# A change to a kernel

A Trainium2 kernel in raw Bass. Each change is traced through the code before it is run; then its result is given, and at the end why.

## The inputs

From the reference program:

~~~python
kernel_name = 'mk_cond_resid_d2_seqx_r4_969e3c'
~~~

The reference program's inputs, by name, type and shape:

~~~text
x: float32 [2, 1024, 256]
fside_Bx8_0: float32 [2, 8]
condB_sharedgateprob: float32 [2]
itok_B_0_2: int32 [2]
L0_cond_Wg: float32 [8, 256, 1024]
L0_cond_Wu: float32 [8, 256, 1024]
L0_cond_Wd: float32 [8, 1024, 256]
L0_cond_Sg: float32 [256, 1024]
L0_cond_Su: float32 [256, 1024]
L0_cond_Sd: float32 [1024, 256]
L1_cond_W1: float32 [256, 64]
L1_cond_b1: float32 [64]
L1_cond_v: float32 [64]
~~~

## The kernel

This version passes the check below. Parts that the changes do not touch are left out, as marked.

~~~python
import itertools
from contextlib import ExitStack
from math import prod
import concourse.bass as bass
from concourse import mybir
F32 = mybir.dt.float32
F32R = mybir.dt.float32r
I32 = mybir.dt.int32
ALU = mybir.AluOpType
ACT = mybir.ActivationFunctionType
AX_X = mybir.AxisListType.X
P = 128
# ... lines 13 to 16 left out
NP = 7
def cond_resid_kernel(nc, x, fside, shared_gate, prompt_type, Wg, Wu, Wd, Sg, Su, Sd, W1, b1, v, out):
    B, S, D = x.shape
    E, _, F = Wg.shape
    A = W1.shape[1]
    KD = D // P
    NT = S // BANK
# ... lines 24 to 26 left out
    PAIR = 2
    LAG = 2
    HB = LAG + 1
    WR = 3
    DR = 3
    DN = 8
    RAWS = 2
# ... lines 34 to 42 left out
    NU = len(uses)
# ... lines 44 to 50 left out
    round_at = {n - WR: n for n in range(WR, NU)}
    x_dram = x.rearrange("b (h j p) d -> b h p j d", p=P, j=PIECE)
    out_dram = out.rearrange("b (h j p) d -> b h p j d", p=P, j=PIECE)
    with ExitStack() as ctx:
# ... lines 55 to 86 left out
        w0_parts = place("w0_parts", [P, 2, NP - 2, P], F32R, l1_at[1])
# ... lines 88 to 95 left out
        raw = place("raw", [P, RAWS, 8, PAIR * P], F32, work_at)
# ... lines 97 to 134 left out
        zero = sb("zero", [P, 1])
        warm = sb("warm", [P, 1])
        ident = sb("ident", [P, P])
        before = sb("before", [P, P])
        after = sb("after", [P, P])
# ... lines 140 to 211 left out
        wq_kept = nc.dram_tensor("wq_kept", [NU, P, 2, NP, P], F32, kind="Internal").ap()
# ... lines 213 to 216 left out
        e_ps = bank("e_ps")
        v_both = banks("v_both", 2)
# ... lines 219 to 230 left out
        xT_done = sem("xT_done")
        xT_copied = sem("xT_copied")
        xT_own = sem("xT_own")
        s_done = [sem(f"s_done{b}") for b in range(B)]
        w0_stored = sem("w0_stored")
        xs_hi_done = [sem(f"xs_hi_done{b}") for b in range(B)]
        xs_split = [sem(f"xs_split{b}") for b in range(B)]
        staged_g = [sem(f"staged_g{s}") for s in range(RAWS)]
        staged_u = [sem(f"staged_u{s}") for s in range(RAWS)]
# ... lines 240 to 246 left out
        t_step = sem("t_step")
        gu0_hi_done = sem("gu0_hi_done")
        gu0_split = sem("gu0_split")
# ... lines 250 to 258 left out
        p_done = {q: sem(f"p{q}_done") for q in range(1, NP + 1)}
        seeded = sem("seeded")
# ... lines 261 to 351 left out
        X1 = [g_ps, v_ps[1], g_ps, e_ps]
        COL = e_ps[:, 0:NJ]
        ROW = [ps[:, 0:P] for ps in (g_ps, acc[0][NT - 1])]
        BLK = [ps[:, 0:NJ] for ps in (e_ps, v_ps[0])]
        MAXB = [[e_ps, e_ps], [acc[d][NT - 1] for d in range(KD)]]
# ... lines 357 to 370 left out
        LAST = [[g_ps[:], v_ps[0]], [acc[0][1], e_ps[:]]]
        ATT = [[e_ps[:]], [acc[1][1][:, 0:BANK // 2], acc[1][0][:, 0:BANK // 2]]]
# ... lines 373 to 382 left out
        def home(q, p):
            return c_hi[q][p % len(c_hi[q])][:], c_lo[q][p % len(c_lo[q])][:]
        CONST_STEPS = 6 + 6 + 12 + 4 + 6 + 6 + 2 + B * (6 + 6 + 3)
        SQ = {5: 0, 7: 1, 6: 2, 3: 3}
        X1_AT = 20
# ... lines 388 to 393 stand in the diff
            return s_tmp[SQ[q]][:]
        def x_source(b, q):
            if q in SQ:
                return sum_of(b, q)
            t, k = BLOCK[q]
# ... lines 399 to 402 left out
        def load_w(queue, m, w, tiles, rows, sem):
            e, f = uses[m * PAIR]
            n = len(tiles)
            s, at, cols = m % RAWS, tiles[0] * P, slice((f + tiles[0]) * P, (f + tiles[0] + n) * P)
            queue.dma_start(raw[:, s, rows, at:at + n * P],
                            w[e % E][:, cols].rearrange("(k p) f -> p k f", p=P)).then_inc(sem, 16)
        def load_gu(queue, m):
            g, u = (Wg, Wu) if uses[m * PAIR][0] < E else ([Sg], [Su])
            load_w(queue, m, g, range(PAIR), slice(1, 3), staged_g[m % RAWS])
            load_w(queue, m, u, range(PAIR), slice(0, 4, 3), staged_u[m % RAWS])
        MOVES = list(itertools.product(range(KD), range(P // CUT), range(P // CUT)))
        def move_x1(queue, b, n):
            k, a, c = MOVES[n]
            cols = slice(k * P + a * CUT, k * P + (a + 1) * CUT)
# ... lines 417 to 425 left out
        def load_x_cut(queue, k, a):
            rows = slice(a * CUT, (a + 1) * CUT)
# ... lines 428 to 430 left out
        def _(sp):
# ... lines 432 to 434 left out
            load_w(sp, 0, Wg, (1,), slice(1, 3), staged_g[0])
            load_w(sp, 0, Wu, (1,), slice(0, 4, 3), staged_u[0])
            for i in range(NJ // PIECE):
                sp.wait_ge(x_loaded[i], 16)
            load_gu(sp, 1)
            sp.dma_start(probs[:], fside.unsqueeze(0).broadcast_to([P, B, E])).then_inc(gates_loaded, 16)
            sp.dma_start(sg[:], shared_gate.unsqueeze(0).broadcast_to([P, B])).then_inc(gates_loaded, 16)
            load_d(sp, 0)
            load_d(sp, 1)
            sp.dma_start(ptype_i[:], prompt_type.unsqueeze(0).broadcast_to([P, B])).then_inc(l1_loaded, 16)
            sp.dma_start(W1_sb[:], W1.rearrange("(k p) a -> p k a", p=P)).then_inc(l1_loaded, 16)
            for t in range(NT):
                sp.dma_start(b1_sb[t * A:(t + 1) * A, :], b1.unsqueeze(1)).then_inc(l1_loaded, 16)
                sp.dma_start(v_sb[t * A:(t + 1) * A, t:t + 1], v.unsqueeze(1)).then_inc(l1_loaded, 16)
# ... lines 449 to 452 left out
                sp.dma_start(wd_kept[k], wd[:, k % DR].bitcast(F32)).then_inc(wd_stored[k % DR], 16)
            for n in range(NU):
                m = n // PAIR + RAWS
                if n == 0:
                    sp.wait_ge(gu0_split, 1)
# ... lines 458 to 470 stand in the diff
                        load_x_cut(sp, k, n - 4)
                if n % PAIR == 0 and n // PAIR >= KEEP:
                    keep_d(n // PAIR - KEEP)
            def fetch_d(p):
                k = SP0 + p
# ... lines 476 to 482 left out
            for n in range(NU):
# ... lines 484 to 489 left out
                if n == 0:
                    sp.wait_ge(w0_stored, 16)
                sp.dma_start(wq[:, i % WR].bitcast(F32), wq_kept[n]).then_inc(wq_fetched[i % WR], 16)
# ... lines 493 to 508 left out
        def _(pool):
# ... lines 510 to 515 left out
            def t_made(ins):
                t_steps[0] += 1
                ins.then_inc(t_step, 1)
                pool.wait_ge(t_step, t_steps[0])
            nc.gpsimd.memset(zero[:], 0.0).then_inc(ones_ready, 1)
# ... lines 521 to 524 left out
            def split(src, hi, lo, n, hi_done, hi_count, lo_done):
                nc.gpsimd.tensor_tensor(hi, src, zero[:, 0:1].unsqueeze(2).broadcast_to([P, n, P]),
                                        ALU.add).then_inc(hi_done, 1)
                pool.wait_ge(hi_done, hi_count)
                nc.gpsimd.tensor_tensor(lo, src, hi.bitcast(F32), ALU.subtract).then_inc(lo_done, 1)
            def combine(s, cols):
                w = raw[:, s, :, cols]
                n = cols.stop - cols.start
                t_made(nc.gpsimd.tensor_tensor(w[:, 4:6, :], w[:, 1:4:2, :],
                                               w[:, 0:1, :].broadcast_to([P, 2, n]), ALU.subtract))
                t_made(nc.gpsimd.tensor_tensor(w[:, 6, :], w[:, 3, :], w[:, 4, :], ALU.add))
                t_made(nc.gpsimd.tensor_tensor(w[:, 7, :], w[:, 2, :], w[:, 6, :], ALU.subtract))
            def split_d(n):
                if n == 0:
                    pool.wait_ge(staged_d[0], 16)
                own = slice(n * KD, (n + 1) * KD)
                hi, lo = wd[:, 0, 0, own, :], wd[:, 0, 1, own, :]
                nc.gpsimd.tensor_tensor(hi, raw_d[0][:, own, :], zero[:, 0:1].unsqueeze(2).broadcast_to([P, KD, P]),
                                        ALU.add).then_inc(d_hi_done, 1)
                pool.wait_ge(d_hi_done, n + 1)
                nc.gpsimd.tensor_tensor(lo, raw_d[0][:, own, :], hi.bitcast(F32), ALU.subtract).then_inc(d_split, 1)
            def rest_d(k):
                own = slice(0, PAIR * KD)
                pool.wait_ge(d_hi_done, PAIR + k)
                nc.gpsimd.tensor_tensor(wd[:, k % DR, 1, own, :], raw_d[k % RAWD][:, own, :],
                                        wd[:, k % DR, 0, own, :].bitcast(F32), ALU.subtract).then_inc(d_split, PAIR)
            td_steps = [0]
            def sums_d(k):
# ... lines 553 to 557 left out
                td_made(nc.gpsimd.tensor_tensor(w[:, 4:6, :], w[:, 1:4:2, :], w[:, 0:2, :], ALU.subtract))
                td_made(nc.gpsimd.tensor_tensor(w[:, 6, :], w[:, 3, :], w[:, 4, :], ALU.subtract))
                td_made(nc.gpsimd.tensor_tensor(w[:, 7, :], w[:, 2, :], w[:, 6, :], ALU.subtract))
            def rest_td(k):
                pool.wait_ge(td_hi_done, k + 1)
# ... lines 563 to 583 stand in the diff
                                                  pattern=[[sign, P]], channel_multiplier=-sign))
                const(nc.gpsimd.iota(lane_i[:], pattern=[[0, 1]], base=0, channel_multiplier=1))
                const(nc.gpsimd.iota(to_i[:], pattern=[[1, NJ]], base=0, channel_multiplier=0))
                const(nc.gpsimd.tensor_copy(lane[:], lane_i[:]))
                const(nc.gpsimd.tensor_copy(to[:], to_i[:]))
            def lanes():
                for at in LANES[1:]:
                    const(nc.gpsimd.tensor_scalar(lane[at:at + LANE, :], lane[at:at + LANE, :], -float(at), None, ALU.add))
# ... lines 592 to 594 left out
            def lane_parts():
                for k in range(3):
                    const(nc.gpsimd.tensor_tensor(lane[:], lane[:], lane_at[:, k:k + 1], ALU.subtract))
            def lane_signs():
                const(nc.gpsimd.tensor_scalar(first_lane[:], lane_at[:, 0:1], -1.0 / NJ, 1.0, ALU.mult, ALU.add))
                for low, sign, k in ((low_sum, sum_sign, 0), (low_carry, carry_sign, 1)):
                    const(nc.gpsimd.tensor_scalar(low[:], lane_at[:, k:k + 1], lane_at[:, k + 1:k + 2], 1.0 / NJ,
                                                  ALU.subtract, ALU.mult))
                    const(nc.gpsimd.tensor_scalar(sign[:], low[:], -2.0, 1.0, ALU.mult, ALU.add))
# ... lines 604 to 612 left out
            def flags():
# ... lines 614 to 617 left out
                const(nc.gpsimd.tensor_scalar(w_before[:], is_post[:], -1.0, 1.0, ALU.mult, ALU.add))
                const(nc.gpsimd.tensor_scalar(w_after[:], is_pre[:], -1.0, 1.0, ALU.mult, ALU.add))
                const(nc.gpsimd.tensor_tensor(w_self[:], is_pre[:], is_post[:], ALU.add))
            def biases():
                for flag, w in ((f_before, w_before), (f_after, w_after), (f_self, w_self)):
                    const(nc.gpsimd.tensor_scalar(flag[:], w[:], 1.0, -NEG_INF, ALU.subtract, ALU.mult))
                const(nc.gpsimd.tensor_tensor(cnt_slope[:], w_before[:], w_after[:], ALU.subtract))
                const(nc.gpsimd.tensor_scalar(cnt_rest[:], w_after[:], float(S - 1), None, ALU.mult))
                const(nc.gpsimd.tensor_tensor(cnt_rest[:], cnt_rest[:], w_self[:], ALU.add))
            def mask_of(b):
                one = slice(b, b + 1)
                const(nc.gpsimd.tensor_scalar(cnt[:, b, :], pos[:], cnt_slope[:, one], cnt_rest[:, one],
                                              ALU.mult, ALU.add))
                const(nc.gpsimd.tensor_scalar(mask[:, b, :], ident[:], w_self[:, one], None, ALU.mult))
                const(nc.gpsimd.tensor_scalar(mask_part[:], before[:], w_before[:, one], None, ALU.mult))
                const(nc.gpsimd.tensor_tensor(mask[:, b, :], mask[:, b, :], mask_part[:], ALU.add))
            def mask_after(b):
                const(nc.gpsimd.tensor_scalar(mask_part[:], after[:], w_after[:, b:b + 1], None, ALU.mult))
                const(nc.gpsimd.tensor_tensor(mask[:, b, :], mask[:, b, :], mask_part[:], ALU.add))
            def block_masks(b):
                one = slice(b, b + 1)
                for m, one_way, other_way in ((blk_mask, blk_before, blk_after), (blk_mask_to, blk_after, blk_before)):
                    const(nc.gpsimd.tensor_scalar(m[:, b, :], one_way[:], w_before[:, one], None, ALU.mult))
                    const(nc.gpsimd.tensor_scalar(blk_part[:], other_way[:], w_after[:, one], None, ALU.mult))
                    const(nc.gpsimd.tensor_tensor(m[:, b, :], m[:, b, :], blk_part[:], ALU.add))
            def mask_ends(b):
                for m in (mask[:, b, :], blk_mask[:, b, :], blk_mask_to[:, b, :]):
                    const(nc.gpsimd.tensor_scalar(m, m, 1.0, -NEG_INF, ALU.subtract, ALU.mult))
            def wide_mask():
                const(nc.gpsimd.tensor_copy(ident_r[:], ident[:]))
                const(nc.gpsimd.tensor_tensor(mask_wide[:], mask[:, 1, :].unsqueeze(1).broadcast_to([P, BANK // P, P]),
                                              zero[:, 0:1].unsqueeze(2).broadcast_to([P, BANK // P, P]), ALU.add))
            def make_gates():
                pool.wait_ge(gates_loaded, 2 * 16)
                nc.gpsimd.tensor_scalar(sg_rest[:], sg[:], -1.0, 1.0, ALU.mult, ALU.add).then_inc(gate_step, 1)
                nc.gpsimd.tensor_copy(gates[:, :, E:NEXP], sg[:].unsqueeze(2)).then_inc(gate_step, 1)
# ... lines 654 to 668 stand in the diff
                if n % PAIR == 0:
                    if k >= 1:
                        rest_d(k)
                    if k >= 1:
                        rest_td(k - 1)
# ... lines 674 to 680 left out
            def rest_carry(b, n):
                half = slice(n * BANK, (n + 1) * BANK)
                pool.wait_ge(carry_exp, b * NJ + (n + 1) * BANK // P)
                nc.gpsimd.tensor_tensor(carry_low[b][:], carry[b][:, half], low_carry[:, 0:1].broadcast_to([P, BANK]),
# ... lines 685 to 687 left out
                nc.gpsimd.tensor_tensor(carry_r[b][:, half], carry_low[b][:], carry_r[b][:, half].bitcast(F32),
                                        ALU.add).then_inc(carry_done, 1)
            def sums_h(p):
# ... lines 691 to 696 left out
                nc.gpsimd.tensor_tensor(s3[:], a_own[:], a21[p % 2][:], ALU.subtract).then_inc(sum_made["s3"], 1)
                pool.wait_ge(sum_made["s3"], p + 1)
                pool.wait_ge(h_done[1], i + 2)
                nc.gpsimd.tensor_tensor(a21[p % 2][:], a21[p % 2][:], a_own[:], ALU.add).then_inc(sum_made["s1"], 1)
                pool.wait_ge(c_split["s3"], p + 1)
                nc.gpsimd.tensor_tensor(s3[:], a_own[:], s3[:], ALU.subtract).then_inc(sum_made["s2"], 1)
# ... lines 703 to 705 left out
                nc.gpsimd.tensor_tensor(a12[:], a12[:], s3[:], ALU.subtract).then_inc(sum_made["s4"], 1)
            def join():
                joins = [0]
                def joined_to(d, t, src):
                    dst = xT[:, 1, d, t * BANK:(t + 1) * BANK]
                    joins[0] += 1
                    nc.gpsimd.tensor_tensor(dst, dst, src, ALU.add).then_inc(joined, 1)
# ... lines 713 to 720 left out
            def split_x1(n, part):
                two = slice(n * JB, (n + 1) * JB)
                if part == 0:
                    nc.gpsimd.tensor_tensor(x1_hi[:, two, :], x1[0][:, two, :],
                                            zero[:, 0:1].unsqueeze(2).broadcast_to([P, JB, XA]),
                                            ALU.add).then_inc(x1_rounded, 1)
                else:
                    pool.wait_ge(x1_rounded, n + 1 - NB // 2)
                    nc.gpsimd.tensor_tensor(x1_lo[:, two, :], x1[0][:, two, :], x1_hi[:, two, :].bitcast(F32),
                                            ALU.subtract).then_inc(x1_split, 1)
# ... lines 731 to 780 left out
            rows = slice(0, 2 * LANE)
            nc.gpsimd.tensor_tensor(pick[:], blk_pick[rows, :].unsqueeze(2).broadcast_to([2 * LANE, NJ, P]),
                                    zero[rows, 0:1].unsqueeze(2).broadcast_to([2 * LANE, NJ, P]),
                                    ALU.add).then_inc(pick_made, 1)
            half = slice(NJ // 2, NJ)
            pool.wait_ge(prob_hi_done, 1)
            pool.wait_ge(dve_l1, DVE_L1["ediag", 1])
            nc.gpsimd.tensor_tensor(prob_lo[:, half, :], probT[0][:, half, :], prob_hi[:, half, :].bitcast(F32),
                                    ALU.subtract).then_inc(prob_split, 1)
# ... lines 790 to 795 left out
            two = slice(blocks.start, blocks.stop)
            nc.gpsimd.tensor_tensor(x2[:, b, two, :], x2[:, b, two, :], x1[b][:, two, 0:D], ALU.add).then_inc(x1_added, 1)
        @block.scalar
        def _(act):
            load_x(act, 1)
            load_w(act, 0, Wg, (0,), slice(1, 3), first_g)
            load_w(act, 0, Wu, (0,), slice(0, 4, 3), first_u)
            act.wait_ge(ones_ready, 2)
            nc.scalar.activation(warm[:], zero[:], ACT.Silu).then_inc(warm_done, 1)
            def copy_xT(b, *blocks):
                for t, k in blocks:
                    act.wait_ge(xT_done, (b * NT + t) * KD + k + 1)
                    nc.scalar.activation(xT[:, b, k, t * BANK:(t + 1) * BANK], acc[k][t][:],
                                         ACT.Copy).then_inc(xT_copied, 1)
            def round_x(b, q):
                if (b, q) == (1, ROUNDED[1][0]):
                    act.wait_ge(w0_stored, 16)
                if q in SQ:
                    act.wait_ge(s_done[b], SQ[q] + 1)
                elif b == 0:
                    act.wait_ge(xT_done, BLOCK[q][0] * KD + BLOCK[q][1] + 1)
                else:
# ... lines 818 to 824 stand in the diff
                    act.wait_ge(p_done[3], n - WR + 1)
                    act.wait_ge(wq_stored[n % WR], n // WR * 16)
                s, j = n // PAIR % RAWS, n % PAIR
                part = slice(2 if n == 1 else 0, NP)
                nc.scalar.activation(weights(n)[0][:, part, :], raw[:, s, 1 + part.start:8, j * P:(j + 1) * P],
                                     ACT.Copy).then_inc(gu_hi_done, 1)
            def round_d(k):
# ... lines 832 to 835 left out
                own = slice(0, PAIR * KD)
# ... lines 837 to 840 left out
                                     ACT.Copy).then_inc(td_hi_done, 1)
            def seed(i):
                act.wait_ge(p_done[1], i + 1)
                if i >= NU + 2:
                    act.wait_ge(h_done[0], i - 1)
                elif i >= 2:
                    act.wait_ge(h_split[0], i - 1)
                elif i == 1:
                    act.wait_ge(xs_split[0], ROUNDED[0].index(5) + 1)
                nc.scalar.activation(v_ps[i % 2][:], g_ps[:], ACT.Copy).then_inc(seeded, 1)
            def gate_first(i):
                act.wait_ge(p_done[2], i + 1)
                if i >= 2:
                    act.wait_ge(h_done[0], i - 1)
                nc.scalar.activation(silu0[:, i % 2, :], g_ps[:], ACT.Silu).then_inc(silu0_done, 1)
            def keep_p7(i):
                act.wait_ge(p_done[7], i + 1)
                if i > 1:
                    act.wait_ge(up1_done, i - 1)
                nc.scalar.activation(p7_sb[:], e_ps[:], ACT.Copy).then_inc(p7_copied, 1)
            def keep_v(i):
                act.wait_ge(p_done[6], i + 1)
                if i > 1:
                    act.wait_ge(gate1_done, i - 1)
                nc.scalar.activation(v_part[:], v_ps[i % 2][:], ACT.Copy).then_inc(v_copied, 1)
            def gate_second(i):
                if i == 0:
                    act.wait_ge(p_done[4], 1)
                else:
                    act.wait_ge(gate1_done, i)
                    act.wait_ge(h_done[1], i)
                nc.scalar.activation(silu1[:], gate1[:] if i else e_ps[:], ACT.Silu).then_inc(silu1_done, 1)
            def round_h(t, i):
                act.wait_ge(h_done[t], i + 1)
                if i >= HB:
                    act.wait_ge(down_done[t], i - HB + 1)
                nc.scalar.activation(h_hi[t][:, i % HB, :], h_of(t, i), ACT.Copy).then_inc(h_hi_done[t], 1)
# ... lines 878 to 912 left out
            def copy_col(b):
                act.wait_ge(col_done, b + 1)
                nc.scalar.activation(score_col[:, b, :].rearrange("p (n j) -> p n j", j=NJ),
                                     COL.unsqueeze(1).broadcast_to([P, P // NJ, NJ]), ACT.Copy).then_inc(col_ready, 1)
# ... lines 917 to 949 left out
            def round_carry(b, n):
                half = slice(n * BANK, (n + 1) * BANK)
# ... lines 952 to 955 left out
            def exp_probs(b, blocks):
                act.wait_ge(col_ready, b + 1)
                for j in blocks:
                    n, at = j * P // BANK, slice(j * P % BANK, j * P % BANK + P)
# ... lines 960 to 977 left out
            round_x(0, 1)
            round_x(0, 2)
            act.wait_ge(xT_done, KD + 1)
            nc.scalar.activation(X21[0], acc[0][1][:], ACT.Copy).then_inc(xs_hi_done[0], 1)
            act.wait_ge(xs_split[0], 1)
            copy_xT(0, BLOCK[1])
            round_x(0, 4)
            act.wait_ge(staged_g[0], 16)
            nc.scalar.activation(weights(1)[0][:, 0:2, :], raw[:, 0, 1:3, P:PAIR * P], ACT.Copy).then_inc(gu1_hi_done, 1)
            act.wait_ge(xs_split[0], 2)
            copy_xT(0, BLOCK[2])
            gate_first(0)
            round_x(0, 5)
            act.wait_ge(xs_split[0], ROUNDED[0].index(4) + 1)
# ... lines 992 to 1030 stand in the diff
                    round_c("s1", p - 1)
                    round_c("s2", p - 1)
                seed(i + 1)
                gate_second(i)
                first_bank(L1_STEP.get(i))
                if p:
                    round_c("s4", p - 1)
                gate_first(i + 1)
                if p == SPS:
                    round_c("s3", p)
                keep_p7(i + 1)
                round_c("a11", p)
                keep_v(i + 1)
                second_bank(L1_STEP.get(i))
            def odd(i, p):
                if p < SPS:
                    round_c("s3", p)
                if i + 1 < NG:
                    seed(i + 1)
# ... lines 1050 to 1052 left out
                gate_second(i)
                if i + 1 < NG:
                    gate_first(i + 1)
                round_c("a22", p)
                if i + 1 < NG:
                    keep_p7(i + 1)
                round_c("a12", p)
                if i + 1 < NG:
                    keep_v(i + 1)
# ... lines 1062 to 1095 left out
        def _(dve):
# ... lines 1097 to 1099 left out
            def combine_x(b, q):
                a11, a12, a21, a22 = (half_of(b, t, k) for t in range(NT) for k in range(KD))
                if b:
                    dve.wait_ge(xs_split[0], len(ROUNDED[0]))
                    dve.wait_ge(x_turned, KD * NT)
                dst = sum_of(b, q)
                if q == 5:
                    ins = nc.vector.scalar_tensor_tensor(out=dst, in0=a22 if b else acc[1][1][:], scalar=-1.0, in1=a21,
                                                         op0=ALU.mult, op1=ALU.subtract)
                elif q == 7:
                    ins = nc.vector.tensor_tensor(dst, a11, a21 if b else acc[0][1][:], ALU.subtract)
                elif q == 6:
                    dve.wait_ge(s_done[b], SQ[5] + 1)
                    ins = nc.vector.scalar_tensor_tensor(out=dst, in0=sum_of(b, 5), scalar=-1.0, in1=a11,
                                                         op0=ALU.mult, op1=ALU.subtract)
                else:
                    dve.wait_ge(s_done[b], SQ[6] + 1)
                    ins = nc.vector.tensor_tensor(dst, a12, sum_of(b, 6), ALU.subtract)
                ins.then_inc(s_done[b], 1)
            def turn_x(k, t):
                half = slice(t * BANK, (t + 1) * BANK)
                dve.wait_ge(x_cut_loaded[k], P // CUT * 16)
                nc.vector.transpose(xT[:, 1, k, half], x_cut[:, k, half]).then_inc(x_turned, 1)
            def rest_x(b, q):
                dve.wait_ge(xs_hi_done[b], ROUNDED[b].index(q) + 1)
                nc.vector.tensor_tensor(xs_lo[b][:, XQ[q], :], x_source(b, q),
                                        xs_hi[b][:, XQ[q], :].bitcast(F32), ALU.subtract).then_inc(xs_split[b], 1)
            def rest_w(n):
                dve.wait_ge(gu_hi_done, n)
                hi, lo = weights(n)
                s, j = n // PAIR % RAWS, n % PAIR
                part = slice(2 if n == 1 else 0, NP)
                nc.vector.tensor_tensor(lo[:, part, :], raw[:, s, 1 + part.start:8, j * P:(j + 1) * P],
                                        hi[:, part, :].bitcast(F32), ALU.subtract).then_inc(gu_split, 1)
            rest_x(0, 1)
            rest_x(0, 2)
            dve.wait_ge(xs_hi_done[0], ROUNDED[0].index(0) + 1)
            nc.vector.tensor_copy(half_of(0, 1, 0), acc[0][1][:]).then_inc(xT_own, 1)
            nc.vector.tensor_tensor(X21[1], acc[0][1][:], X21[0].bitcast(F32), ALU.subtract).then_inc(xs_split[0], 1)
            dve.wait_ge(xs_hi_done[0], ROUNDED[0].index(4) + 1)
            dve.wait_ge(xT_own, 1)
            combine_x(0, 5)
            rest_x(0, 4)
            dve.wait_ge(gu1_hi_done, 1)
            nc.vector.tensor_tensor(weights(1)[1][:, 0:2, :], raw[:, 0, 1:3, P:PAIR * P],
                                    weights(1)[0][:, 0:2, :].bitcast(F32), ALU.subtract).then_inc(gu1_split, 1)
            dve.wait_ge(xT_copied, COPIED.index(1) + 1)
            dve.wait_ge(xs_split[0], ROUNDED[0].index(0) + 1)
            combine_x(0, 7)
            rest_x(0, 5)
# ... lines 1150 to 1158 stand in the diff
            REST_X1 = {X1_AT + 9 + 2 * k: (q,) for k, q in enumerate(ROUNDED[1])}
            def gate_of(i):
                b, n = groups[i][:2]
                e = uses[n][0]
                return gates[:, b, e:e + 1]
            def second_gate(i):
                dve.wait_ge(p_done[4], i + 1)
                dve.wait_ge(v_copied, i)
                if i:
                    dve.wait_ge(silu1_done, i)
                nc.vector.tensor_tensor(gate1[:], e_ps[:], v_part[:], ALU.add).then_inc(gate1_done, 1)
            def second_up(i):
                dve.wait_ge(p_done[5], i + 1)
                dve.wait_ge(p7_copied, i)
                if 1 <= i <= PAIR:
                    dve.wait_ge(h_done[1], i)
                nc.vector.tensor_tensor(up1[:], v_ps[i % 2][:], p7_sb[:], ALU.add).then_inc(up1_done, 1)
            def hidden_second(i):
                dve.wait_ge(silu1_done, i + 1)
                if i:
                    dve.wait_ge(up1_done, i)
                else:
                    dve.wait_ge(p_done[3], 1)
                if i >= NU:
                    r, p = i - NU, (i - NU) // PAIR
                    if i == NU:
                        dve.wait_ge(gu_split, NU - 1)
                        dve.wait_ge(gu0_split, 3)
                        dve.wait_ge(d_split, NU)
                        dve.wait_ge(td_split, NU // PAIR)
                    if r % PAIR == 0:
                        dst = a21[p % 2]
                        if p >= 2:
                            dve.wait_ge(c_split["s1"], p - 1)
                    else:
                        dst = a_own
                        dve.wait_ge(c_split["a11"], p + 1)
                        if p < SPS:
                            dve.wait_ge(sum_made["s3"], p + 1)
                else:
                    dst = h1
                    if i:
                        dve.wait_ge(h_split[1], i)
                    else:
                        dve.wait_ge(gate_step, 3)
                nc.vector.scalar_tensor_tensor(out=dst[:], in0=silu1[:], scalar=gate_of(i), in1=up1[:] if i else UP0_BANK[:],
                                               op0=ALU.mult, op1=ALU.mult).then_inc(h_done[1], 1)
            def hidden_first(i):
                if i == 0:
                    dve.wait_ge(gate_step, 3)
                dve.wait_ge(silu0_done, i + 1)
                dve.wait_ge(p_done[3] if i else p_done[6], i + 1)
                if i < NU:
                    dst = v_ps[i % 2][:]
                else:
                    r, p = i - NU, (i - NU) // PAIR
                    if r % PAIR == 0:
                        dst = a_own[:]
                        if p:
                            dve.wait_ge(c_split["a22"], p)
                            dve.wait_ge(sum_made["s2"], p)
                    else:
                        dst = a12[:]
                        if p:
                            dve.wait_ge(c_split["s4"], p)
                nc.vector.scalar_tensor_tensor(out=dst, in0=silu0[:, i % 2, :], scalar=gate_of(i),
                                               in1=v_ps[i % 2][:], op0=ALU.mult, op1=ALU.mult).then_inc(h_done[0], 1)
            def rest_c(q, p):
# ... lines 1227 to 1230 left out
                nc.vector.tensor_tensor(lo, src[:], hi.bitcast(F32), ALU.subtract).then_inc(c_split[q], 1)
            def empty(i):
# ... lines 1233 to 1239 left out
                nc.vector.tensor_tensor(dst, TURN, dst, ALU.add).then_inc(emptied, 1)
            def rest_h(t, i):
                dve.wait_ge(h_hi_done[t], i + 1)
                nc.vector.tensor_tensor(h_lo[t][:, i % HB, :], h_of(t, i), h_hi[t][:, i % HB, :].bitcast(F32),
                                        ALU.subtract).then_inc(h_split[t], 1)
            def add_acc(t):
                half = slice(t * BANK, (t + 1) * BANK)
                dve.wait_ge(down_done[t], NU)
                for d in range(KD):
                    nc.vector.tensor_tensor(xT[:, 0, d, half], acc[d][t][:], xT[:, 0, d, half],
                                            ALU.add).then_inc(acc_read[t], 1)
            def last_adds():
                dve.wait_ge(res_step, 4)
                dve.wait_ge(emptied, LAST_TURN - FIRST_TURN + 1)
                for t, d, at, n in ((0, 0, 0, BANK), (0, 1, 0, BANK), (1, 0, 0, BANK),
# ... lines 1255 to 1259 left out
                    nc.vector.tensor_tensor(some, LAST[t][d][:, at:at + n], some, ALU.add).then_inc(acc_read[t], 1)
# ... lines 1261 to 1276 left out
                step_done("before", b, nc.vector.tensor_tensor_scan(
                    row_before[b][:, 1:P], row[b][:, 0:P - 1], row[b][:, 0:P - 1], NEG_INF, ALU.max, ALU.max))
                step_done("after", b, nc.vector.tensor_tensor_scan(
                    row_after[b][:, P - 2::-1], row[b][:, P - 1:0:-1], row[b][:, P - 1:0:-1], NEG_INF,
                    ALU.max, ALU.max))
# ... lines 1282 to 1344 left out
            def rest_sum(b):
                dve.wait_ge(sum_rounded, b + 1)
                nc.vector.scalar_tensor_tensor(out=blk_sum[:, b, :], in0=SUM[b], scalar=low_sum[:, 0:1],
                                               in1=blk_sum[:, b, :].bitcast(F32), op0=ALU.mult,
                                               op1=ALU.add).then_inc(sum_copied, 1)
            def finish(b, *parts):
                for k in parts:
                    blocks = PARTS[b][k]
                    j, n = blocks.start, b * NJ + blocks.start
                    some, at = slice(j, blocks.stop), slice(j % HEAD, j % HEAD + len(blocks))
# ... lines 1355 to 1360 left out
                    if (b, k) == SCALED:
                        continue
                    after_step(f"rden{j}", b)
                    for i in blocks:
                        nc.vector.scalar_tensor_tensor(out=x2[:, b, i, :], in0=pair[:, i % HEAD, 0:D],
                                                       scalar=rden[:, b, i:i + 1], in1=x1[b][:, i, 0:D],
                                                       op0=ALU.mult, op1=ALU.add).then_inc(out_done, 1)
# ... lines 1368 to 1379 left out
                elif k in (5, 6):
                    spread_out(0, k - 5)
            def second_layer_bank(k):
                if k == 3:
                    carried_maxima(0)
# ... lines 1385 to 1406 stand in the diff
                hidden_first(i)
                rest_h(1, i)
                rest_h(0, i)
                if i in TURN_X1:
                    turn_x(*TURN_X1[i])
                for q in COMBINE_X1.get(i, ()):
                    combine_x(1, q)
                for q in REST_X1.get(i, ()):
                    rest_x(1, q)
            def even(i, p):
                second_gate(i)
# ... lines 1418 to 1420 left out
                second_up(i)
                hidden_second(i)
                second_layer_bank(L1_STEP.get(i))
                if p == 0:
                    c12, c22 = into("s4", 1), into("s1", 1)
                    nc.vector.tensor_tensor(c12, c12, c22, ALU.subtract).then_inc(x_less, 1)
# ... lines 1427 to 1429 left out
                hidden_first(i)
# ... lines 1431 to 1436 left out
            def odd(i, p):
                second_gate(i)
                empty(i - 1)
                second_up(i)
                hidden_second(i)
# ... lines 1442 to 1444 left out
                hidden_first(i)
# ... lines 1446 to 1449 left out
            def last_odd(i, p):
# ... lines 1451 to 1456 left out
                nc.vector.tensor_tensor(res[:], P_BANK["s2"], res[:], ALU.add).then_inc(res_step, 1)
# ... lines 1458 to 1460 left out
                nc.vector.tensor_tensor(p7_sb[:], P_BANK["s3"], res[:], ALU.add).then_inc(res_step, 1)
# ... lines 1462 to 1465 left out
                nc.vector.tensor_tensor(c11, P_BANK["a11"], c11, ALU.add).then_inc(res_step, 1)
                block_weights(0)
                dve.wait_ge(res_step, 2)
                nc.vector.tensor_tensor(c21, c21, p7_sb[:], ALU.add).then_inc(res_step, 1)
# ... lines 1470 to 1493 left out
        def _(pe):
            def transpose_x(t):
                n = NJ // NT
                for k in range(KD):
# ... lines 1498 to 1502 left out
                    mm.then_inc(xT_done, 1)
            def keep_busy(n, *banks):
                for k in range(n):
                    nc.tensor.matmul(banks[k % len(banks)][:], blank[:, 0:P], blank[:], start=True, stop=True)
# ... lines 1507 to 1510 left out
            def product(q, i, ps, start):
                b = groups[i][0]
                if i == first_of_b[b]:
                    pe.wait_ge(xs_split[b], XQ[q] + 1)
                elif i == 1:
                    pe.wait_ge(xs_split[0], ROUNDED[0].index(q) + 1)
# ... lines 1517 to 1519 left out
            def first_group(first_half):
# ... lines 1521 to 1528 left out
                for ps, w, t, signals in steps:
                    for k in range(KD):
                        if ps is g_ps:
                            pe.wait_ge(gu0_split, 1)
                            pe.wait_ge(xs_split[0], k + 1)
                        elif ps is v_ps[0]:
                            pe.wait_ge(gu0_split, 2)
                        elif ps is e_ps and k == 0:
                            pe.wait_ge(xs_split[0], ROUNDED[0].index(0) + 1)
                        elif ps is e_ps:
                            pe.wait_ge(xs_split[0], ROUNDED[0].index(4) + 1)
                        else:
                            pe.wait_ge(xT_copied, COPIED.index(4) + 1)
# ... lines 1542 to 1576 left out
            def p3(i):
                pe.wait_ge(up1_done, i)
                product(3, i, v_ps[i % 2], False)
            def down(t, i):
                b, n, first, end = groups[i]
                pe.wait_ge(d_split, n + 1)
                if first and b == 0:
                    pe.wait_ge(xs_split[0], len(ROUNDED[0]))
                    pe.wait_ge(xT_own, 1)
                    pe.wait_ge(xT_copied, len(BLOCK))
# ... lines 1587 to 1703 left out
            def bank_free(n):
# ... lines 1705 to 1710 left out
                elif n >= len(POOLED):
                    if n - len(POOLED) in BY_ACT:
                        pe.wait_ge(scaled, BY_ACT.index(n - len(POOLED)) + 1)
# ... lines 1714 to 1766 left out
                    pe.wait_ge(silu0_done, L1_AT + L1_EVERY * k + 2)
                    score_rows(0)
            pe.wait_ge(blank_ready, 1)
            keep_busy(7, *v_ps)
            pe.wait_ge(ident_ready, 1)
# ... lines 1772 to 1778 stand in the diff
            gate_end(1)
            p7(1)
            p6(1)
            for i in range(1, NG):
                if i == L1_AT:
# ... lines 1784 to 1792 left out
                        own_sum("a11", p)
                        own_sum("s3", p)
                    else:
                        own_sum("s2", p)
                elif i >= LAG:
# ... lines 1798 to 1807 stand in the diff
                if i >= NU + LAG:
                    turn_sum(i)
                elif i >= LAG:
                    down(1, i - LAG)
            last_down(0, 1)
# ... lines 1813 to 1856 left out
~~~

## The check

Each version is built for the chip and then run in the instruction-level simulator with its race detector on. The run must end, and the outputs must be finite and agree with the reference within bounds. A version can fail by a data race, a semaphore race, a deadlock, NaN or inf, wrong values, a read of memory that it has not written, or a refusal by the build. The simulator fills memory that was never written with NaN and refuses most reads of bytes that still belong to an earlier tile. The race detector takes semaphore waits and drains, with what follows from them, as order. Queue order serves between TensorE's matmuls and transposes, except in the row-tile case below; on another engine it does not order a compute instruction's write after an earlier compute instruction's read, whatever the distance. It also counts as data races, when nothing orders them, two engines on one PSUM bank and 32-partition quadrant, reads included; two matmuls from different row tiles of one tiling mode into one bank and quadrant; and two Pool instructions in which different Q7 cores both read or both write the same 16 partitions, the cores being counted from each operand's start partition. A wait on an engine's compute instruction covers its earlier compute instructions. Most reads of SBUF or PSUM bytes last written under another tensor's name are refused, padding included.

## Change 1, to the kernel above

~~~diff
--- before.py
+++ after.py
@@ -388,6 +388,10 @@
         BLOCK = {1: (0, 0), 2: (0, 1), 4: (1, 1)}
         ROUNDED = ((1, 2, 0, 4, 5, 7, 6, 3), (1, 2, 7, 6, 4, 5, 3))
         COPIED = (1, 2, 4)
+        def sums_made(n):
+            singles = range(PAIR, 3 * PAIR)
+            before = n // PAIR if n not in singles else 1 + n - PAIR
+            return 3 * (before + 1 + (len(singles) // PAIR if n >= singles.stop else 0))
         def sum_of(b, q):
             if b == 0:
                 return {7: acc[0][1], 5: v_ps[1], 6: acc[0][0], 3: acc[1][0]}[q][:]
@@ -458,13 +462,13 @@
                     sp.dma_start(wq_kept[0][:, :, 0:2, :], wq[:, 0, :, 0:2, :].bitcast(F32)).then_inc(wq_stored[0], 16)
                     continue
                 sp.wait_ge(gu_split, n)
-                if n == 1:
-                    sp.wait_ge(gu0_split, 3)
-                    sp.dma_start(wq_kept[0][:, :, 2:NP, :], w0_parts[:].bitcast(F32)).then_inc(w0_stored, 16)
-                if n % PAIR == PAIR - 1 and m < NU // PAIR:
+                if n % PAIR == PAIR - 1 and PAIR < m < NU // PAIR:
                     load_gu(sp, m)
                 sp.dma_start(wq_kept[n], wq[:, n % WR].bitcast(F32)).then_inc(wq_stored[n % WR], 16)
-                if n == 1:
+                if n == 2:
+                    sp.wait_ge(gu0_split, 3)
+                    load_gu(sp, PAIR)
+                    sp.dma_start(wq_kept[0][:, :, 2:NP, :], w0_parts[:].bitcast(F32)).then_inc(w0_stored, 16)
                     load_d(sp, 2)
                 if 4 <= n < 4 + P // CUT:
                     for k in range(KD):
@@ -563,21 +567,30 @@
                 nc.gpsimd.tensor_tensor(wd[:, k % DR, 1, 4:DN, :], raw_d[k % RAWD][:, 4:DN, :],
                                         wd[:, k % DR, 0, 4:DN, :].bitcast(F32), ALU.subtract).then_inc(td_split, 1)
             def combine_pair(m):
-                s = m % RAWS
-                if m:
-                    pool.wait_ge(staged_g[s], (m // RAWS + 1) * 16)
-                    pool.wait_ge(staged_u[s], (m // RAWS + 1) * 16)
-                    combine(s, slice(0, PAIR * P))
-                    return
+                pool.wait_ge(staged_g[m % RAWS], (m // RAWS + 1) * 16)
+                pool.wait_ge(staged_u[m % RAWS], (m // RAWS + 1) * 16)
+                combine(m % RAWS, slice(0, PAIR * P))
+            def combine_one(n):
+                m, j = n // PAIR, n % PAIR
+                pool.wait_ge(staged_g[m % RAWS], (m // RAWS + 1) * 16)
+                pool.wait_ge(staged_u[m % RAWS], (m // RAWS + 1) * 16)
+                combine(m % RAWS, slice(j * P, (j + 1) * P))
+            def split_first():
                 hi, lo = weights(0)
-                w = raw[:, s, :, 0:P]
+                w = raw[:, 0, :, 0:P]
                 pool.wait_ge(first_g, 16)
                 split(w[:, 1:3, :], hi[:, 0:2, :], lo[:, 0:2, :], 2, gu0_hi_done, 1, gu0_split)
                 pool.wait_ge(first_u, 16)
                 split(w[:, 0:4:3, :], UP0[0], UP0[1], 2, gu0_hi_done, 2, gu0_split)
-                pool.wait_ge(staged_g[s], 16)
-                pool.wait_ge(staged_u[s], 16)
-                combine(s, slice(0, PAIR * P))
+            def parts_hi():
+                pool.wait_ge(xT_done, KD * NT)
+                nc.gpsimd.tensor_tensor(w0_parts[:, 0], raw[:, 0, 3:8, 0:P],
+                                        zero[:, 0:1].unsqueeze(2).broadcast_to([P, NP - 2, P]),
+                                        ALU.add).then_inc(gu0_hi_done, 1)
+            def parts_lo():
+                pool.wait_ge(gu0_hi_done, 3)
+                nc.gpsimd.tensor_tensor(w0_parts[:, 1], raw[:, 0, 3:8, 0:P], w0_parts[:, 0].bitcast(F32),
+                                        ALU.subtract).then_inc(gu0_split, 1)
             def edges():
                 for m, sign in ((before, 1), (after, -1)):
                     const(nc.gpsimd.affine_select(out=m[:], in_=ones[:], compare_op=ALU.is_gt, fill=0.0, base=0,
@@ -654,15 +667,19 @@
                 pool.wait_ge(gate_step, 2)
                 nc.gpsimd.tensor_tensor(gates[:, :, 0:E], probs[:], sg_rest[:].unsqueeze(2).broadcast_to([P, B, E]),
                                         ALU.mult).then_inc(gate_step, 1)
+            split_first()
             combine_pair(0)
+            combine_one(2)
+            make_gates()
+            parts_hi()
+            combine_one(3)
+            parts_lo()
             for n in range(NU):
-                if n % PAIR == 0 and n + PAIR < NU:
+                if n == PAIR:
+                    combine_one(4)
+                    combine_one(5)
+                elif n % PAIR == 0 and n and n + PAIR < NU:
                     combine_pair(n // PAIR + 1)
-                if n == 0:
-                    make_gates()
-                if n == 0:
-                    pool.wait_ge(xT_done, KD * NT)
-                    split(raw[:, 0, 3:8, 0:P], w0_parts[:, 0], w0_parts[:, 1], NP - 2, gu0_hi_done, 3, gu0_split)
                 if n < PAIR:
                     split_d(n)
                 k = n // PAIR - 1
@@ -818,7 +835,7 @@
                     act.wait_ge(x_turned, BLOCK[q][1] * NT + BLOCK[q][0] + 1)
                 nc.scalar.activation(xs_hi[b][:, XQ[q], :], x_source(b, q), ACT.Copy).then_inc(xs_hi_done[b], 1)
             def round_w(n):
-                act.wait_ge(t_step, 3 * (n // PAIR + 1))
+                act.wait_ge(t_step, sums_made(n))
                 if n == 2:
                     act.wait_ge(p_done[3], 1)
                 if n >= WR:
@@ -992,39 +1009,46 @@
             copy_xT(0, BLOCK[4])
             round_x(0, 7)
             round_w(1)
+            seed(1)
             round_x(0, 6)
+            gate_second(0)
+            round_w(2)
+            keep_p7(1)
+            gate_first(1)
+            round_h(0, 0)
+            keep_v(1)
+            round_x(0, 3)
+            seed(2)
+            round_w(3)
+            gate_second(1)
+            keep_p7(2)
+            gate_first(2)
+            round_h(1, 0)
+            keep_v(2)
+            round_h(0, 1)
+            seed(3)
+            round_h(1, 1)
             ROUND_X1 = {X1_AT + 8 + 2 * k: (q,) for k, q in enumerate(ROUNDED[1])}
-            for i in range(NU):
-                seed(i + 1)
-                if i == 0:
-                    round_w(2)
-                elif i == 1:
-                    round_w(3)
+            for i in range(PAIR, NU):
+                if i > PAIR:
+                    seed(i + 1)
                 gate_second(i)
-                if i == 0:
-                    round_x(0, 3)
-                elif i == PAIR:
+                if i == PAIR:
                     round_w(4)
                 gate_first(i + 1)
-                if i < PAIR:
-                    keep_p7(i + 1)
-                    round_h(0, i)
-                    keep_v(i + 1)
-                    round_h(1, i)
-                else:
-                    round_h(1, i)
-                    keep_p7(i + 1)
-                    round_h(0, i)
-                    keep_v(i + 1)
-                if i in round_at and i > 1:
+                round_h(1, i)
+                keep_p7(i + 1)
+                round_h(0, i)
+                keep_v(i + 1)
+                if i in round_at:
                     round_w(round_at[i])
                 for q in ROUND_X1.get(i, ()):
                     round_x(1, q)
                 if i == PAIR:
                     round_td(0)
-                if i % PAIR and i > 1:
+                if i % PAIR:
                     round_td(i // PAIR)
-                elif i and i % PAIR == 0:
+                else:
                     round_d(i // PAIR)
             def even(i, p):
                 if p:
@@ -1150,9 +1174,6 @@
             combine_x(0, 6)
             rest_x(0, 7)
             rest_w(1)
-            dve.wait_ge(xs_hi_done[0], ROUNDED[0].index(6) + 1)
-            dve.wait_ge(xT_copied, COPIED.index(2) + 1)
-            combine_x(0, 3)
             rest_x(0, 6)
             COMBINE_X1 = {X1_AT + 2 * k: (q,) for k, q in enumerate(SQ)}
             TURN_X1 = {X1_AT - 8 + 2 * k * NT + 2 * t: (k, t) for k in range(KD) for t in range(NT)}
@@ -1385,22 +1406,28 @@
                     block_args(0)
                 elif k in (6, 7):
                     prob_args(0, k - 6)
-            for i in range(NU):
-                if i == 0:
-                    rest_w(2)
-                    rest_x(0, 3)
+            hidden_first(0)
+            rest_w(2)
+            dve.wait_ge(xT_copied, COPIED.index(2) + 1)
+            combine_x(0, 3)
+            rest_h(0, 0)
+            second_gate(1)
+            hidden_second(0)
+            second_up(1)
+            rest_x(0, 3)
+            rest_w(3)
+            hidden_first(1)
+            rest_h(1, 0)
+            rest_h(0, 1)
+            hidden_second(1)
+            second_up(2)
+            second_gate(2)
+            for i in range(PAIR, NU):
+                if i == PAIR:
+                    rest_h(1, 1)
                 else:
                     second_gate(i)
                     second_up(i)
-                if 1 <= i <= PAIR:
-                    rest_h(1, i - 1)
-                    if i == 1:
-                        rest_w(3)
-                if i < PAIR:
-                    hidden_first(i)
-                    hidden_second(i)
-                    rest_h(0, i)
-                    continue
                 hidden_second(i)
                 if i - 1 in round_at:
                     rest_w(round_at[i - 1])
@@ -1772,7 +1799,6 @@
             transpose_x(0)
             keep_busy(2, *v_ps)
             transpose_x(1)
-            keep_busy(2, e_ps)
             first_group(True)
             gate_start(1)
             first_group(False)
@@ -1798,10 +1824,13 @@
                     down(0, i - LAG)
                 if i + 1 < NG:
                     gate_end(i + 1)
-                p3(i)
+                if i > 1:
+                    p3(i)
                 if i + 1 < NG:
                     p7(i + 1)
                     p6(i + 1)
+                if i == 1:
+                    p3(i)
                 second_bank(L1_STEP.get(i))
                 if i == NG - 1:
                     last_down(0, 0)
~~~

### Trace

**Step 1. The hunks in order.**
- Hunk 1 adds `sums_made(n)`, a target for semaphore `t_step`.
- Hunk 2 (sp) moves `load_gu(sp, PAIR)` (raw slot 0), the `w0_parts` store and `load_d(sp, 2)` from n=1 to n=2. It touches `gu0_split`, `w0_stored`, `staged_g/u[0]`.
- Hunk 3 (Pool) takes `split_first` out of `combine_pair` and adds `combine_one`, `parts_hi`, `parts_lo`; it touches `raw`, `w0_parts`, `gu0_hi_done`.
- Hunk 4 (Pool) gives the new order of these calls.
- Hunk 5 (ACT) makes `round_w` wait for `sums_made(n)`.
- Hunk 6 (ACT) unrolls groups 0 and 1: `seed(1)` now precedes `round_x(0, 6)`. Banks are `v_ps`, `e_ps`, `g_ps`, `acc[0][0]` and `acc[1][0]`.
- Hunk 7 (DVE) removes `combine_x(0, 3)` and its waits from the start.
- Hunk 8 (DVE) unrolls groups 0 and 1, with `combine_x(0, 3)` after `rest_w(2)`.
- Hunk 9 (PE) drops `keep_busy(2, e_ps)`.
- Hunk 10 (PE) puts `p3(1)` after `p7(2)` and `p6(2)`.

**Step 2. Does `sums_made` match Pool's order?** Each `combine` makes three `t_made` steps. Pool runs pair 0 (total 3), use 2 (6), use 3 (9), use 4 (12), use 5 (15), then pair 3 at n=4 (18). With `singles` = 2..5 the function gives n=0 and 1: 3; n=2: 3*(1+1)=6; n=3: 9; n=4: 12; n=5: 15; n=6: 3*(3+1+2)=18; n=8: 21. All agree, so the targets are exact.

**Step 3. Can the reload of raw slot 0 overrun its readers?** At n=2 sp has `wait_ge(gu_split, 2)` and then `wait_ge(gu0_split, 3)` before `load_gu(sp, PAIR)`. Readers of slot 0 are `split_first`, `combine_pair(0)`, `parts_hi`, `parts_lo`, `round_w(1)` and `rest_w(1)`. `gu0_split` 3 comes from `parts_lo`, the last Pool reader of slot 0; `gu_split` 1 comes from `rest_w(1)`, which waited for `round_w(1)`. For slot 1, n=3 gives m=3, `2 < 3`, after `gu_split` 3. Staged counts stay at 16 then 32. `load_gu` is covered; `load_d`'s own body is left out, and it is only issued later.

**Step 4. Pool's split of `w0_parts`.** `parts_hi` brings `gu0_hi_done` to 3 after 1 and 2 in `split_first`. `parts_lo` waits for 3 before it reads `w0_parts[:, 0]`. The `combine_one(3)` between them writes raw slot 1, columns 128..255, which `parts_lo` does not read. Operands are the same kinds as before, all in SBUF. The store reads after `gu0_split` 3. This place holds.

**Step 5. ACT's first trips: `seed(1)`.** The new order is `round_x(0, 7)`, `round_w(1)`, `seed(1)`, `round_x(0, 6)`. The body is `nc.scalar.activation(v_ps[i % 2][:], g_ps[:], ACT.Copy)`, so `seed(1)` writes all of `v_ps[1]`. The same bank holds the x sum for product 5: `return {7: acc[0][1], 5: v_ps[1], 6: acc[0][0], 3: acc[1][0]}[q][:]`.

Who reads that sum? `round_x(0, 5)` on ACT, `rest_x(0, 5)` on DVE, and `combine_x(0, 6)` on DVE through `in0=sum_of(b, 5)`. The DVE order is `combine_x(0, 7)`, `rest_x(0, 5)`, `combine_x(0, 6)`, `rest_x(0, 7)`, `rest_w(1)`.

Question: what holds `seed(1)` until `combine_x(0, 6)` has read `v_ps[1]`? Its own wait is `act.wait_ge(xs_split[0], ROUNDED[0].index(5) + 1)`. `ROUNDED[0]` is (1, 2, 0, 4, 5, 7, 6, 3), so the target is 5. The increments in DVE order are 1, 2, 0, 4, 5: the fifth is `rest_x(0, 5)`, the instruction in front of `combine_x(0, 6)`. That wait does not cover the combine.

**Step 6. Other paths to that order.** Before the change `round_x(0, 6)` stood ahead of `seed(1)`; its `act.wait_ge(s_done[b], SQ[q] + 1)` with SQ[6]=2 asks for `s_done[0]` 3, the increment of `combine_x(0, 6)` itself. Now that wait follows the write.

The waits remaining in front, from `round_x(0, 7)` on, are these. `round_x(0, 7)` needs `s_done[0]` 2, which `combine_x(0, 7)` gives. `round_w(1)` needs `t_step` 3, from Pool's `combine_pair(0)`, whose waits are on the loads and its own steps. `seed(1)` also needs `p_done[1]` 2, from PE's `p1(1)`.

On PE, the printed `product` waits for i=1, q=1 with `xs_split[0]` 1. The printed waits of `first_group` ask for `xs_split[0]` at most 4, `gu0_split` at most 2 and `xT_copied` 3. None reaches `combine_x(0, 6)`. The body of `gate_start` is left out; no printed PE wait names `s_done`, and no unseen wait is assumed.

So an ACT write and a DVE read of `v_ps[1]` have no order between them. They also share a PSUM bank and all four quadrants. The Trainium skill, page PSUM, says any two of these engines on one bank and quadrant at once collide, and asks for a semaphore guard by bank. The detector takes only semaphore waits and drains, with what follows from them, as order between these two engines, so being early in practice does not help the combine.

**Step 7. Remaining places: deadlock in the new order.** DVE `hidden_first(0)` needs `silu0_done` 1, `p_done[6]` 1 and `gate_step` 3. `rest_w(2)` needs `round_w(2)`, issued on ACT after `gate_second(0)`, which needs only `p_done[4]` 1. `combine_x(0, 3)` precedes ACT's `round_x(0, 3)`; between them ACT needs `round_h(0, 0)`, which needs `h_done[0]` 1 from `hidden_first(0)`. No cycle shows.

`seed(2)` needs `h_split[0]` 1, which `rest_h(0, 0)` gives before `second_gate(1)`. `hidden_first(1)` needs `p3(1)`, now behind `p6(2)`; `p6(2)` uses `v_ps[0]` seeded by `seed(2)`, which does not depend on `hidden_first(1)`. `p3(1)` waits for `up1_done` 1, from `second_up(1)`, which is earlier in DVE's order. `product(3, 1)` needs `xs_split[0]` 8, from `rest_x(0, 3)`, also earlier.

**Step 8. Group 1 to 2 buffers.** `hidden_second(1)` reads `up1` before `second_up(2)` rewrites it, with `wait_ge(h_done[1], 2)` between. `second_gate(2)` rewrites `gate1` after `silu1_done` 2. `hidden_second(2)` rewrites `h1` after `h_split[1]` 2, from `rest_h(1, 1)`. `seed(3)` rewrites `v_ps[1]` after `h_split[0]` 2. The middle and last trips keep the old body. These hold as far as printed.

**Step 9. `keep_busy(2, e_ps)` removed.** It wrote only filler with `start=True` and raised no printed semaphore; nothing printed waits on it.

**Step 10. Weighing.** One fault stands: `seed(1)` overwrites `v_ps[1]` while `combine_x(0, 6)` may still read it. It is missing order, so it appears on any schedule, early in the run, unless an unprinted PE wait happens to carry the order. Counts, slots and progress otherwise close. The forecast is that the race detector reports a data race on `v_ps[1]`.

Verdict before the run: it fails with a data race (chance of passing: 13 in 100).

### Result

The version failed with a data race.

~~~text
PsumBankConflict: PSUM bank conflict (core 0): Activation WRITE(v_both) and the earlier DVE READ(v_both) both use PSUM bank 7, partitions 0-31, and nothing orders them: the earlier instruction is DVE instruction #11 and engine Activation is only synchronized with DVE instructions through #10.
Prior Instruction I-6317 : DVE TensorScalarPtr wait:S[s_done0]>=1 out=[dt.float32@acc_of0_set:[[1024, 128], [1, 512]]] in=[dt.float32@v_both_set+512:[[1024, 128], [1, 512]], -1, dt.float32@xT_50_set:[[4096, 128], [1, 512]]] op0=AluOpType.mult reverse0=False op1=AluOpType.subtract reverse1=False apply_transpose=False is_tensor_scalar_addr=False is_scalar_tensor_tensor=True is_tensor_tensor_scan=False negate_second_output=False  update:S[s_done0]++1
Current Instruction I-2346 : ACT Activation wait:S[xs_split0]>=5 out=[dt.float32@v_both_set+512:[[1024, 128], [1, 512]]] in=[dt.float32@g_ps_set:[[512, 128], [1, 512]], 0, 1, 0] func=ActivationFunctionType.Copy  update:S[seeded]++1
~~~

## Trying a fix

Steps 5 and 6 found it: DVE #11, `I-6317`, is `combine_x(0, 6)` reading `v_ps[1]`; `seed(1)` waits for `xs_split0` 5, which reaches only #10, `rest_x(0, 5)`. `seed(1)` itself must wait for `s_done[0]` 3, so the new ACT order can stay.

~~~diff
--- before.py
+++ after.py
@@ -864,5 +864,5 @@
                     act.wait_ge(h_split[0], i - 1)
                 elif i == 1:
-                    act.wait_ge(xs_split[0], ROUNDED[0].index(5) + 1)
+                    act.wait_ge(s_done[0], SQ[6] + 1)
                 nc.scalar.activation(v_ps[i % 2][:], g_ps[:], ACT.Copy).then_inc(seeded, 1)
             def gate_first(i):
~~~

`s_done[0]` reaches 3 when `combine_x(0, 6)` ends, which also covers `rest_x(0, 5)` and, through that instruction's wait, the read by `round_x(0, 5)`. `combine_x(0, 6)` needs nothing that ACT issues after `seed(1)`, so no cycle arises. The fourth increment, from `combine_x(0, 3)`, comes after the counted ones. The remaining risk is a second fault in the unrolled groups that left-out PE waits hide; the printed waits there close. Chance of passing: 80 in 100.

The patched version passed the check.

The pass confirms that waiting for `s_done[0]` 3 closes the reported pair and that the new order finishes in the simulator; the patched version was not run on a chip. The wait cures the fault and gives up only the overlap of `seed(1)` with `combine_x(0, 6)`. "`seed(1)` itself must wait" is too strong: `round_x(0, 6)` put back in front would carry the same order. No other printed place needs mending, and no hunk was tested alone.

## Why change 1 failed

The deciding rule, in the message and on the PSUM page of the Trainium skill, is that two engines on one bank and quadrant need a semaphore between them. Before the change the `s_done` wait of `round_x(0, 6)`, ahead of `seed(1)`, supplied it. A chip can be harmed: the page has an overlap raise `PSUM_COLLISION` with wrong data, and a seed that lands first spoils the sum. How often that would happen was not measured.

The trace in hindsight. Steps 5 and 6 decided it, and the message gives the same pair.

Step 3 is false in "Readers of slot 0 are": its list omits the ACT and DVE reads of `raw[:, 0, 1:3, P:PAIR * P]`. Its close survives, since these precede `round_w(1)` and `rest_w(1)` on their engines.

The open doubt of Step 6, that an unprinted PE wait might carry the order, is settled by the message: none did. Step 3 left `load_d` aside as unseen, and Step 8 rests on printed lines only. The pass of the patched version settles in the simulator the progress claims of Step 7.

To carry over. When an instruction that reads or writes a PSUM bank moves ahead of another on its engine, list every access that another engine makes to the same bank and quadrants, reads and writes alike, and check that remaining waits still order each of them with the moved instruction. A wait once made by the overtaken instruction no longer counts.
